# A change to a kernel

A Trainium2 kernel in raw Bass. Each change is traced through the code before it is run; then its result is given, and at the end why.

## The inputs

From the reference program:

~~~python
kernel_name = 'mk_macaron_d2_jaxref_r8_3252b5'
~~~

The reference program's inputs, by name, type and shape:

~~~text
L0_attn_x: float32 [16, 256, 128]
L0_attn_w_qkv: float32 [384, 128]
L0_attn_w_gated: float32 [128, 128]
L0_attn_w_proj: float32 [128, 128]
L0_attn_gn_weight: float32 [128]
L0_attn_gn_bias: float32 [128]
L0_ffn_rW1: float32 [128, 512]
L0_ffn_rb1: float32 [512]
L0_ffn_rW2: float32 [512, 512]
L0_ffn_rb2: float32 [512]
L0_ffn_rW3: float32 [512, 8]
L0_ffn_rb3: float32 [8]
L0_ffn_eW1: float32 [8, 128, 512]
L0_ffn_eb1: float32 [8, 512]
L0_ffn_eW2: float32 [8, 512, 128]
L0_ffn_eb2: float32 [8, 128]
L1_attn_w_qkv: float32 [384, 128]
L1_attn_w_proj: float32 [128, 128]
L1_attn_b_proj: float32 [128]
L1_ffn_wq: float32 [128, 128]
L1_ffn_wk: float32 [128, 128]
L1_ffn_wv: float32 [128, 128]
L1_ffn_wp: float32 [128, 128]
L1_ffn_wo: float32 [128, 128]
L1_ffn_ln1_g: float32 [128]
L1_ffn_ln1_b: float32 [128]
L1_ffn_ln2_g: float32 [128]
L1_ffn_ln2_b: float32 [128]
L1_ffn_sel_w: float32 [128, 32]
L1_ffn_keys: float32 [32, 128, 128]
L1_ffn_values: float32 [32, 128, 128]
~~~

## The kernel

This version passes the check below. Parts that the changes do not touch are left out, as marked.

~~~python
from contextlib import ExitStack
import numpy as np
import concourse.bass as bass
from concourse import mybir
F32 = mybir.dt.float32
F32R = mybir.dt.float32r
BF16 = mybir.dt.bfloat16
U32 = mybir.dt.uint32
ALU = mybir.AluOpType
ACT = mybir.ActivationFunctionType
AX = mybir.AxisListType
P = 128
B, T, C = 16, 256, 128
TT = T // P
H, HD = 16, 8
QUAD = 4
E0, HID, CAP = 8, 512, 40
KH = HID // P
E1, TOPK = 32, 4
# ... lines 20 to 25 stand in the diff
class Ring:
    def __init__(self, psum, filled, emptied, per, banks):
        self.psum, self.filled, self.emptied, self.per, self.banks = psum, filled, emptied, per, banks
    def nth(self, item, k):
        return item[0] * self.per + k + 1
    def bank(self, item, k):
        return self.psum[:, (item[1] * self.per + k) % self.banks, :]
    def done(self, item, k):
        return self.nth(item, k) + self.banks
class Pool_:
    def __init__(self, nc, ctx, tag):
        self.nc, self.ctx, self.tag, self.sems = nc, ctx, tag, []
        ctx.callback(self.clear)
    def clear(self):
        if self.sems:
            self.nc.clear_and_free_semaphores(self.sems)
            self.nc.all_engine_barrier()
    def sb(self, name, shape, dt=F32):
        return self.ctx.enter_context(self.nc.sbuf_tensor(f"{self.tag}_{name}", shape, dt))
    def ps(self, name, shape, dt=F32):
        return self.ctx.enter_context(self.nc.psum_tensor(f"{self.tag}_{name}", shape, dt))
    def sem(self, name):
        self.sems.append(self.nc.alloc_semaphore(f"{self.tag}_{name}"))
        return self.sems[-1]
def is_first(s, at=0):
# ... lines 51 to 53 left out
def before(item, n=1):
# ... lines 55 to 57 left out
def routed_ffn(nc, tag, x_sb, k, w):
    G, GT, NB = B // 2, 4, 4
    S = E0 * CAP
    SW, NW = 2 * CAP, E0 // 2
    XW = NB * CAP
    W = GT * P
    HR, KR = 4, 3
    x_g = x_sb[:, :, :].rearrange("p (g t) c -> p g t c", t=GT)
    with ExitStack() as ctx:
        a = Pool_(nc, ctx, tag)
        xn = a.sb("xn", [P, 2, GT, C])
        stats, mv = a.sb("stats", [P, GT, 6]), a.sb("mv", [P, GT, 2])
        veps, rstd = a.sb("veps", [P, GT]), a.sb("rstd", [P, GT])
        xt = a.sb("xt", [P, W])
# ... lines 72 to 79 left out
        mask = a.sb("mask", [P, GT, E0], BF16)
        off, pos = a.sb("off", [P, GT, E0]), a.sb("pos", [P, GT, E0])
        d = a.sb("d", [P, GT * E0, CAP])
        xd = a.sb("xd", [P, E0, NB, CAP])
# ... lines 84 to 90 stand in the diff
            group, q, e = s - 1, (s - 2) // 2, 4 * (s % 2)
            route, given, expert, closed = s < G, 0 <= group < G, 2 <= s < G + 2, s >= 4 and s % 2 == 0
            if s == 0:
                orders["ra"] += [("x", 0), ("h1", (0, 0)), ("h1", (0, 2))]
                orders["rv"] += [("h1", (0, 1)), ("h1", (0, 3))]
            if given:
                orders["rv"].append(("count", group))
# ... lines 98 to 135 left out
        block = ctx.enter_context(nc.Block())
# ... lines 137 to 139 left out
        def _(sp):
            if w.load is not None:
                w.load(sp)
                w.load_positions(sp)
# ... lines 144 to 711 left out
        self.psum, self.filled, self.emptied, self.banks = psum, filled, emptied, banks
        self.fills = fills
    def _place(self, it, name):
        s, par = it
# ... lines 716 to 720 left out
        at = present.index(name)
# ... lines 722 to 724 left out
    def bank(self, it, name):
        return self.psum[:, self._place(it, name)[1] % self.banks, :]
    def done(self, it, name):
        return self.nth(it, name) + self.banks
class Pipeline:
    LAST = B + 2
# ... lines 731 to 746 left out
def heads_of(v):
    def at(vm, par, t):
        whole = vm[:, par, t, :, :]
        return bass.AP(whole.tensor, whole.offset, [list(whole.ap[0]), [C + HD, QUAD], [QUAD * HD, H // QUAD], [1, HD]])
    return at(*v)
# ... lines 752 to 754 left out
USED = 6 * HD
BOUNCED, LANDED = 16 * 6, 16 * 2
def write_slots(sp, parts, scratch, bounced):
    slots = scratch.rearrange("u n c t -> u c n t")
    sp.dma_start(slots[0, :, 0:3, :], parts[:, 0, 0, :].unsqueeze(1).to_broadcast([P, 3, T])).then_inc(bounced, 16)
    sp.dma_start(slots[0, :, 3:5, :], parts[:, 1, 0, :].unsqueeze(1).to_broadcast([P, 2, T])).then_inc(bounced, 16)
    sp.dma_start(slots[0, :, 5:6, :], parts[:, 2:3, 0, :]).then_inc(bounced, 16)
    sp.dma_start(slots[1, :, 0:3, :], parts[:, 0:3, 1, :]).then_inc(bounced, 16)
    sp.dma_start(slots[1, :, 3:5, :], parts[:, 0:2, 1, :]).then_inc(bounced, 16)
    sp.dma_start(slots[1, :, 5:6, :], parts[:, 0:1, 1, :]).then_inc(bounced, 16)
class Bench:
    def __init__(self, psum, filled, emptied, order, banks=2):
        self.psum, self.filled, self.emptied, self.order, self.banks = psum, filled, emptied, order, banks
        self.place = {item: n for n, item in enumerate(order)}
        self.turn = {}
        for n, (name, i) in enumerate(order):
            self.turn[name, i] = 1 + sum(1 for other, _ in order[:n] if emptied[other] is emptied[name])
    def bank(self, name, i):
        return self.psum[:, self.place[name, i] % self.banks, :]
    def full(self, eng, name, i):
        eng.wait_ge(self.filled, self.place[name, i] + 1)
    def done(self, eng, name, i):
        eng.wait_ge(self.emptied[name], self.turn[name, i])
    def free(self, eng, name, i):
        if self.place[name, i] >= self.banks:
            self.done(eng, *self.order[self.place[name, i] - self.banks])
def stack_parts(sp, parts, scratch, qs, ks, parts_ready, bounced, stacked, passed, sr):
    def step(it, inner=False):
        i, par = it
# ... lines 784 to 799 left out
        for u, dst in enumerate((qs, ks)):
# ... lines 801 to 805 left out
def retention(nc, tag, x_sb, k, io):
    x_b = x_sb[:, :, :].rearrange("p (b t) c -> p b t c", t=TT)
    NS, DB, AR, SB, VB = 16, 3, 3, 5, 4
    LAST = B + 3
    with ExitStack() as ctx:
        a = Pool_(nc, ctx, tag)
        w0, wp = a.sb("w0", [P, 6, C]), a.sb("wp", [P, C])
        rope, causal, group = a.sb("rope", [P, 4, T]), a.sb("causal", [P, P]), a.sb("group", [P, P])
        gnw, gnb = a.sb("gnw", [P, 2]), a.sb("gnb", [P, 1])
        stats, mv = a.sb("stats", [P, TT, 6]), a.sb("mv", [P, TT, 2])
        veps, rstd = a.sb("veps", [P, TT]), a.sb("rstd", [P, TT])
        xn, xt = a.sb("xn", [P, TT, C]), a.sb("xt", [P, T])
        qp, kp = a.sb("qp", [P, 2, T]), a.sb("kp", [P, 2, T])
        qk, rest = a.sb("qk", [P, 2, T]), a.sb("rest", [P, 2, T])
        parts = a.sb("parts", [P, 2, 3, 2, T], BF16)
        qs, ks = k.qs, k.ks
        scratch = nc.dram_tensor(f"{tag}_scratch", (2, 2, 6, P, T), BF16, kind="Internal").ap()
        vm = a.sb("vm", [P, VB, TT, QUAD, C])
# ... lines 824 to 828 left out
        yn, gated = a.sb("yn", [P, T]), a.sb("gated", [P, T])
        ob = a.sb("ob", [P, TT, C])
        y_ps = a.ps("y", [P, 2, 512])
        sd, so = a.ps("sd", [P, DB, QUAD, P]), a.ps("so", [P, QUAD, P])
        order = []
# ... lines 834 to 836 left out
        desk_taken, desk_turned = a.sem("desk_taken"), a.sem("desk_turned")
        emptied = {name: desk_taken for name in ("xt", "o", "gm", "v", "gv", "g")}
        emptied.update(q=desk_turned, k=desk_turned)
        desk = Bench(a.ps("desk", [P, 2, 512]), a.sem("desk_filled"), emptied, order)
# ... lines 841 to 846 left out
        LOADS = 16 * 7
        block = ctx.enter_context(nc.Block())
        def batch(s, lag):
            return s - lag if 0 <= s - lag < B else None
        def at(s, n, slot):
            return batch(s, slot // NS) if n == slot % NS else None
        @block.sync
        def _(sp):
            for dst, src in ((w0[:, :, :], io["w0"].rearrange("p (n c) -> p n c", c=C)), (rope[:, :, :], io["rope"]),
                             (group[:, :], io["group"]), (gnw[:, 0:1], io["gnw"]), (causal[:, :], io["causal"]),
                             (gnb[:, :], io["gnb"]), (wp[:, :], io["w0p"])):
                sp.dma_start(dst, src).then_inc(loaded, 16)
            for i in range(B):
                par = i % 2
                sp.wait_ge(parts_ready, i + 1)
# ... lines 862 to 864 left out
                sp.wait_ge(bounced, (i + 1) * BOUNCED)
                if i:
                    sp.wait_ge(stacked, i * LANDED)
                for u, dst in enumerate((qs, ks)):
                    sp.dma_start(dst[0:USED, par, :, :].rearrange("s h t -> s (h t)"),
                                 scratch[par, u].rearrange("n (d h) t -> (n d) (h t)", h=H)).then_inc(stacked, 16)
            sp.wait_ge(stacked, B * LANDED)
        @block.tensor
        def _(pe):
            def scores(i, r, half):
                par, n = i % 2, (i * QUAD + r) * 2 + half
                if r == 0 and half == 0:
                    pe.wait_ge(stacked, (i + 1) * LANDED)
                if n >= DB:
                    pe.wait_ge(masked, n - DB + 1)
# ... lines 880 to 886 stand in the diff
                    return
                n = i * QUAD + r
                if n:
# ... lines 890 to 896 stand in the diff
                if r == 0:
                    desk.done(pe, "v", i)
                    if i >= 2:
                        pe.wait_ge(yn_ready, i - 1)
                pe.wait_ge(masked, 2 * n + 2)
                pe.wait_ge(copied, n + 1)
                for j in range(QUAD):
                    q = slice(j * QUAD * HD, (j + 1) * QUAD * HD)
# ... lines 905 to 910 left out
                mm.then_inc(av_done, 1)
            def project(s, n):
                i = at(s, n, 6)
                if i is not None:
                    pe.wait_ge(xn_ready, (i + 1) * TT)
# ... lines 916 to 987 left out
            def copy(dst, src):
                return nc.scalar.activation(dst, src, ACT.Copy)
# ... lines 990 to 1065 left out
            def measure(i):
                if i:
                    dve.wait_ge(xn_ready, i * TT)
                for t in range(TT):
                    nc.vector.bn_stats(stats[:, t, :], x_b[:, i, t, :]).then_inc(ln_stats, 1)
                dve.wait_ge(ln_stats, (i + 1) * TT)
                nc.vector.memset(k.idle, 0.0)
                for t in range(TT):
                    last = nc.vector.bn_aggr(mv[:, t, :], stats[:, t, :])
                last.then_inc(ln_aggr, 1)
# ... lines 1076 to 1207 left out
def positions_weights(nc, a, io, w):
    w.selw, w.ln = a.sb("selw", [P, E1]), a.sb("ln", [P, 4])
    w.ws = a.sb("ws", [ROWS, 2, H, C], BF16)
# ... lines 1211 to 1213 left out
    scratch = nc.dram_tensor("wp_scratch", (6, P, C), BF16, kind="Internal").ap()
    def load(sp):
# ... lines 1216 to 1222 left out
        for first, run in RUNS:
            for u in range(2):
                sp.dma_start(w.ws[first * HD:(first + run) * HD, u, :, :].rearrange("s h f -> s (h f)"),
                             slots_of(scratch[u], run, 2 * P * C, C)).then_inc(w.ws_stacked, 16)
        sp.wait_ge(w.small_loaded, w.small_count)
        sp.wait_ge(w.ws_stacked, STACKED)
    def split(dve):
        dve.wait_ge(w.wp_loaded, 16)
        nc.vector.tensor_copy(w.wp_parts[:, 0, :, :], w.wp[:, :, :]).then_inc(w.wp_split, 1)
        dve.wait_ge(w.wp_split, 1)
        nc.vector.tensor_tensor(w.wp_rest[:, :, :], w.wp[:, :, :], w.wp_parts[:, 0, :, :], ALU.subtract)\
            .then_inc(w.wp_split, 1)
        dve.wait_ge(w.wp_split, 2)
        nc.vector.tensor_copy(w.wp_parts[:, 1, :, :], w.wp_rest[:, :, :]).then_inc(w.wp_split, 1)
        dve.wait_ge(w.wp_split, 3)
        nc.vector.tensor_tensor(w.wp_parts[:, 2, :, :], w.wp_rest[:, :, :], w.wp_parts[:, 1, :, :], ALU.subtract)\
            .then_inc(w.wp_split, 1)
    w.load_positions, w.split_positions = load, split
def relative_ffn(nc, tag, x_sb, k, w, io):
    with ExitStack() as ctx:
        a = Pool_(nc, ctx, tag)
        x2t = a.sb("x2t", [P, B * TT, P])
        gates = a.sb("gates", [P, B * TT, E1])
# ... lines 1246 to 1252 stand in the diff
    SB = 2 if rel else 4
    NR, RRS, AHEAD, RAW = 16, 8, 5, 4
    TURN = 2 if rel else 3
    VALUES = TURN + 5
    with ExitStack() as ctx:
        a = Pool_(nc, ctx, tag)
        wq, wo = a.sb("wq", [P, 3, C]), a.sb("wo", [P, C])
        stats, mv = a.sb("stats", [P, TT, 6]), a.sb("mv", [P, TT, 2])
        veps, rstd = a.sb("veps", [P, TT]), a.sb("rstd", [P, TT])
        xn, xt = a.sb("xn", [P, TT, C]), a.sb("xt", [P, T])
        qk, rest = a.sb("qk", [P, 2, T]), a.sb("rest", [P, 2, T])
        parts = a.sb("parts", [P, 2, 3, 2, T], BF16)
        qs, ks = k.qs, k.ks
        scratch = nc.dram_tensor(f"{tag}_scratch", (2, 2, 6, P, T), BF16, kind="Internal").ap()
        vm = a.sb("vm", [P, 2, TT, QUAD, C])
        nm = a.sb("nm", [P, SB, 2])
        zs = a.sb("zs", [P, 2, TT, H])
        pr = a.sb("pr", [P, 4, 2, T])
        pts = a.sb("pts", [P, 2, TT, QUAD, T])
        rz, rz8, rzb = a.sb("rz", [P, TT, H]), a.sb("rz8", [P, TT, H, HD]), a.sb("rzb", [P, T])
        yn, ob = a.sb("yn", [P, T]), a.sb("ob", [P, TT, C])
        if rel:
            src = a.sb("src", [P, B, TT, C])
            pe_t, turn = yn, a.sb("turn", [P, 2, T])
# ... lines 1277 to 1288 left out
            bp = a.sb("bp", [P, C])
        sr = Ring(a.ps("sr", [P, SB, 512]), a.sem("sr_filled"), a.sem("sr_emptied"), NR, SB)
        tr = [Ring(a.ps(f"tr{e}", [P, 1, 512]), a.sem(f"tr{e}_filled"), a.sem(f"tr{e}_emptied"), NR // 2, 1)
              for e in range(2)]
        y_ps = a.ps("y", [P, 512])
        desk = Desk(a.ps("desk", [P, 1, 512]), a.sem("desk_filled"), a.sem("desk_emptied"),
                    [("rz", 3), ("v", 1), ("o", 3), ("xt", 0), ("qk", 0)] + ([("x2t", 3), ("sel", 3)] if rel else []), 1)
# ... lines 1296 to 1309 left out
        block = ctx.enter_context(nc.Block())
# ... lines 1311 to 1323 left out
        LOADS = 16 * (4 if rel else 3)
        @block.sync
        def _(sp):
            sp.dma_start(wq[:, :, :], io["w4" if rel else "w5"].rearrange("p (n c) -> p n c", c=C)).then_inc(loaded, 16)
            sp.dma_start(wo[:, :], io["w4p" if rel else "w5p"]).then_inc(loaded, 16)
            if rel:
                sp.dma_start(pe_t[:, :], io["pe"]).then_inc(loaded, 16)
                sp.dma_start(turn[:, :, :], io["turn"]).then_inc(loaded, 16)
            else:
                sp.dma_start(bp[:, :], io["b5p"].partition_broadcast(P)).then_inc(loaded, 16)
            stack_parts(sp, parts, scratch, qs, ks, parts_ready, bounced, stacked, passed, sr)
        @block.tensor
        def _(pe):
# ... lines 1337 to 1339 left out
            def relate(b, hs):
                if hs == 0:
                    pe.wait_ge(stacked, b[0] * LANDED + LANDED)
                pe.wait_ge(ur.emptied, ur.nth(b, hs))
# ... lines 1344 to 1350 stand in the diff
                r, jj, t = n // QUAD, n // 2 % 2, n % 2
                pe.wait_ge(sr.emptied, sr.nth(b, n))
                if rel and t == 0:
                    pe.wait_ge(rr_lo_ready, b[0] * H + n + 2)
# ... lines 1355 to 1361 stand in the diff
                        nc.tensor.matmul(out, rr_hi[at], pe_hi[:, :], start=False, stop=False)
                        nc.tensor.matmul(out, rr_hi[at], pe_lo[:, :], start=False, stop=False)
                        mm = nc.tensor.matmul(out, rr_lo[at], pe_hi[:, :], start=False, stop=True)
                mm.then_inc(sr.filled, 1)
            def turn_round(b, n):
                ring = tr[n % 2]
                pe.wait_ge(ring.emptied, ring.nth(b, n // 2))
                pe.wait_ge(sr.emptied, sr.done(b, n))
# ... lines 1370 to 1375 left out
            def values(b, r):
                for e in range(2):
                    pe.wait_ge(tr[e].emptied, tr[e].done(b, 2 * r + 1))
                if r == 0 and later_than(b, 1):
                    pe.wait_ge(yn_ready, b[0])
                for st in range(TT):
                    for j in range(QUAD):
                        q = slice(j * QUAD * HD, (j + 1) * QUAD * HD)
                        mm = nc.tensor.matmul(y_ps[q, 0:T], vm[:, b[1], st, r, q], pts[:, r % 2, st, j, :],
                                              start=(r == 0 and st == 0), stop=(r == QUAD - 1 and st == TT - 1),
                                              skip_group_check=True)
# ... lines 1387 to 1474 left out
            def copy(dst, src_):
                return nc.scalar.activation(dst, src_, ACT.Copy)
# ... lines 1477 to 1583 left out
            def measure(i, value, stats_, mv_, stats_sem, aggr_sem, used=None):
                if used is not None and not is_first(i):
                    dve.wait_ge(used, i)
                for t in range(TT):
                    nc.vector.bn_stats(stats_[:, t, :], value(t)).then_inc(stats_sem, 1)
                dve.wait_ge(stats_sem, i * TT + TT)
                nc.vector.memset(k.idle, 0.0)
                for t in range(TT):
                    last = nc.vector.bn_aggr(mv_[:, t, :], stats_[:, t, :])
                last.then_inc(aggr_sem, 1)
# ... lines 1594 to 1607 left out
            def maxima(b, n):
                dve.wait_ge(sr.filled, sr.nth(b, n))
                nc.vector.tensor_reduce(nm[:, n % SB, :], sr.bank(b, n).rearrange("p (x s) -> p x s", x=2), AX.X,
                                        ALU.max, negate=True).then_inc(nm_ready, 1)
# ... lines 1612 to 1781 left out
def mixture(nc, tag, x_sb, k, io, x2t, gates):
    G, GT, HB, RB, GB, SB = 8, 4, 4, 3, 2, 4
    LAG, W = 3, GT * P
# ... lines 1785 to 1788 left out
        full = a.sb("full", [P, SB, CHUNK, P])
# ... lines 1790 to 1797 left out
        yt = a.sb("yt", [P, W])
        scratch = nc.dram_tensor(f"{tag}_gates", (2, E1, W), F32, kind="Internal").ap()
        hr, y_ps = a.ps("hr", [P, HB, 512]), a.ps("y", [P, 2, 512])
        turned, gturned = a.ps("turned", [P, 512]), a.ps("gturned", [P, 512])
# ... lines 1802 to 1807 left out
        block = ctx.enter_context(nc.Block())
# ... lines 1809 to 1980 left out
def constants(nc, a, cst):
# ... lines 1982 to 1984 left out
    half = a.sb("half", [P, 24])
    k.idle = a.sb("idle", [P, 1])[:, :]
    k.ident = table[:, 0:P]
# ... lines 1988 to 1990 left out
    k.gather = table[:, 2 * P + CAP + E0 + E1:2 * P + CAP + 2 * E0 + E1]
    k.tri_bf, k.ones_bf = bf[:, 0:P], bf[:, P:2 * P]
    k.eps, k.minus_half, k.minus_one = half[:, 0:8], half[:, 8:16], half[:, 16:24]
# ... lines 1994 to 2000 stand in the diff
        a = Pool_(nc, ctx, "load")
        table_in, zeroed = a.sem("table_in"), a.sem("zeroed")
        x_t, first = x.rearrange("b (t p) c -> p (b t) c", p=P), 4
        block = ctx.enter_context(nc.Block())
        @block.sync
        def _(sp):
            sp.dma_start(k.table[:, :], k.source).then_inc(table_in, 16)
            sp.dma_start(x_sb[:, 0:first, :], x_t[:, 0:first, :]).then_inc(k.x_first, 16)
            w.load_router(sp)
            sp.dma_start(x_sb[:, first:, :], x_t[:, first:, :]).then_inc(k.x_rest, 16)
        @block.vector
        def _(dve):
            nc.vector.memset(k.ones_bf, 1.0).then_inc(k.loaded, 1)
            nc.vector.memset(k.eps, EPS).then_inc(k.loaded, 1)
            nc.vector.memset(k.minus_half, -0.5).then_inc(k.loaded, 1)
            nc.vector.memset(k.minus_one, -1.0).then_inc(k.loaded, 1)
            dve.wait_ge(table_in, 16)
            nc.vector.tensor_copy(k.tri_bf, k.table[:, P:2 * P]).then_inc(k.loaded, 1)
            dve.sem_inc(k.loaded, 1)
        @block.gpsimd
        def _(pool):
            for n, (tile, rows) in enumerate(((w.ws, slice(32, 64)), (w.ws, slice(64, ROWS)))):
                nc.gpsimd.memset(tile[rows, :, :, :].rearrange("p a h t -> p (a h t)"), 0.0).then_inc(zeroed, 1)
                pool.wait_ge(zeroed, n + 1)
# ... lines 2025 to 2028 left out
        block = ctx.enter_context(nc.Block())
        @block.sync
        def _(sp):
            sp.dma_start(out.rearrange("b (t p) c -> p (b t) c", p=P), x_sb[:, :, :]).then_inc(stored, 16)
            sp.wait_ge(stored, 16)
# ... lines 2034 to 2049 left out
        for dst, src in ((w.rw1, io["rW1"]), (w.rb1[:, :], io["rb1"]), (w.rw2, io["rW2"]),
                         (w.rb2[:, :], io["rb2"]), (w.rw3_in[:, :, :], io["rW3"]),
                         (w.rb3[:, :], io["rb3"].partition_broadcast(P))):
            sp.dma_start(dst, src).then_inc(w.router_loaded, 16)
    def load(sp):
        for dst, src in ((w.ew1[:, :, :], io["eW1"]), (w.eb1[:, :, :], io["eb1"]), (w.eb2[:, :], io["eb2"]),
                         (w.ew2[:, :, :, :], io["eW2"])):
# ... lines 2057 to 2061 left out
def program(nc, io, stages=(1, 2, 3, 4, 5, 6)):
    with ExitStack() as ctx:
        a = Pool_(nc, ctx, "all")
        x_sb = a.sb("x", [P, B * TT, C])
# ... lines 2066 to 2085 left out
def shape_tables():
    i = np.arange(P)
    cst = np.concatenate([np.eye(P), (i[:, None] < i[None, :]).astype(float), np.tile(np.arange(CAP), (P, 1)),
                          np.tile(np.arange(E0), (P, 1)), np.tile(np.arange(E1), (P, 1)),
                          (i[:, None] % 32 == np.arange(E0)[None, :]).astype(float)], 1)
    half = np.arange(0, HD, 2)
# ... lines 2092 to 2094 left out
    rope = np.stack([np.cos(freq) * scale, np.sin(freq) * scale * sign, np.cos(freq) / scale,
                     np.sin(freq) / scale * sign])
    gamma = (1.0 - 2.0 ** (-5.0 - np.arange(H)))[None, :, None, None]
    power = (np.arange(T) - T // 2)[None, None, None, :]
    rope = np.repeat(rope.transpose(2, 0, 1), H, 0).reshape(HD, H, 4, T)
    rope = np.concatenate([rope[:, :, 0:2] * gamma ** power * HD ** -0.5, rope[:, :, 2:4] * gamma ** -power], 2).reshape(P, 4, T)
    causal = (i[:, None] <= i[None, :]).astype(float)
    group = np.kron(np.eye(H), np.full((HD, HD), 1.0 / HD))
    w = 1.0 / 10000.0 ** (np.arange(0, C, 2) / C)
    ang = w[:, None] * np.arange(T)[None, :]
# ... lines 2105 to 2115 stand in the diff
    out = {
        "x": v["L0_attn_x"],
        "rW1": v["L0_ffn_rW1"], "rb1": col(v["L0_ffn_rb1"]),
        "rW2": v["L0_ffn_rW2"].reshape(KH, P, HID).transpose(1, 0, 2), "rb2": col(v["L0_ffn_rb2"]),
        "rW3": v["L0_ffn_rW3"].reshape(KH, P, E0).transpose(1, 0, 2), "rb3": v["L0_ffn_rb3"],
        "eW1": v["L0_ffn_eW1"].transpose(1, 0, 2),
        "eb1": v["L0_ffn_eb1"].reshape(E0, KH, P).transpose(2, 0, 1),
        "eW2": v["L0_ffn_eW2"].reshape(E0, KH, P, C).transpose(2, 0, 1, 3), "eb2": v["L0_ffn_eb2"].T,
# ... lines 2124 to 2130 stand in the diff
        "ln": np.stack([v["L1_ffn_ln1_g"], v["L1_ffn_ln1_b"], v["L1_ffn_ln2_g"], v["L1_ffn_ln2_b"]], 1),
        "selw": v["L1_ffn_sel_w"], "keys": v["L1_ffn_keys"].transpose(1, 0, 2),
        "values": v["L1_ffn_values"].transpose(1, 0, 2),
# ... lines 2134 to 2139 left out
    arrays, io = {}, {}
    for name, a in {**layouts(inputs), **shape_tables()}.items():
        arrays[f"in_{name}"] = np.ascontiguousarray(a)
        io[name] = nc.dram_tensor(f"in_{name}", a.shape, mybir.dt.from_np(a.dtype), kind="ExternalInput").ap()
# ... lines 2144 to 2146 left out
~~~

## The check

Each version is built for the chip and then run in the instruction-level simulator with its race detector on. The run must end, and the outputs must be finite and agree with the reference within bounds. A version can fail by a data race, a semaphore race, a deadlock, NaN or inf, wrong values, a read of memory that it has not written, or a refusal by the build. The simulator fills memory that was never written with NaN and refuses most reads of bytes that still belong to an earlier tile.

## Change 1, to the kernel above

~~~diff
--- before.py
+++ after.py
@@ -20,6 +20,7 @@
 EPS = 1e-5
 SLOTS = 6
 ROWS = 96
+KROWS = ROWS + 3 * H // 2
 QSLOT = (0, 0, 0, 1, 1, 2)
 KSLOT = (0, 1, 2, 0, 1, 0)
 RUNS = ((0, 3), (3, 2), (5, 1))
@@ -84,7 +85,7 @@
         hh = w.shared[:, 0:HR * KH * XW].rearrange("p (e j s) -> p e j s", e=HR, j=KH)
         eot = a.sb("eot", [P, NB, E0, CAP])
         eos, own = a.sb("eos", [ROWS, NB, NW, C]), a.sb("gts", [ROWS, GT, NW, P])
-        stack = [k.qs[:, n, :, :].rearrange("p h t -> p (h t)").bitcast(F32) for n in range(2)]
+        stack = [k.qs[0:ROWS, n, :, :].rearrange("p h t -> p (h t)").bitcast(F32) for n in range(2)]
         gts = [stack[0].rearrange("p (t v c) -> p t v c", t=GT, v=NW), own, stack[1].rearrange("p (t v c) -> p t v c", t=GT, v=NW)]
         orders = {"ra": [], "rv": [], "ea": [], "ev": []}
         for s in range(G + 3):
@@ -880,7 +881,7 @@
                 block_ = slice(half * P, (half + 1) * P)
                 for j in range(QUAD):
                     h = j * QUAD + r
-                    mm = nc.tensor.matmul(sd[:, n % DB, j, :], ks[:, par, h, block_], qs[:, par, h, block_], start=True,
+                    mm = nc.tensor.matmul(sd[:, n % DB, j, :], ks[0:ROWS, par, h, block_], qs[0:ROWS, par, h, block_], start=True,
                                           stop=True)
                 mm.then_inc(sd_filled, 1)
                 if half:
@@ -890,7 +891,7 @@
                     pe.wait_ge(copied, n)
                 for j in range(QUAD):
                     h = j * QUAD + r
-                    mm = nc.tensor.matmul(so[:, j, :], ks[:, par, h, 0:P], qs[:, par, h, P:T], start=True, stop=True)
+                    mm = nc.tensor.matmul(so[:, j, :], ks[0:ROWS, par, h, 0:P], qs[0:ROWS, par, h, P:T], start=True, stop=True)
                 mm.then_inc(so_filled, 1)
             def values(i, r):
                 n = i * QUAD + r
@@ -1246,7 +1247,430 @@
         softmax_attention(nc, f"{tag}a", x_sb, k, io, w, x2t, gates)
         mixture(nc, f"{tag}m", x_sb, k, io, x2t, gates)
 def plain_attention(nc, tag, x_sb, k, io):
-    softmax_attention(nc, tag, x_sb, k, io)
+    x_b = x_sb[:, :, :].rearrange("p (b t) c -> p b t c", t=TT)
+    NS, NB, VB, SB, PB = 16, 3, 4, 2, 3
+    SCORES, TURNED = 2 * NS, 3 * NS + 2
+    HALF = H // 2
+    TOP = 3 * HALF
+    MOVED = 16
+    LAST = B + 3
+    with ExitStack() as ctx:
+        a = Pool_(nc, ctx, tag)
+        wq, wo, bp = a.sb("wq", [P, 3, C]), a.sb("wo", [P, C]), a.sb("bp", [P, C])
+        stats, mv = a.sb("stats", [P, TT, 6]), a.sb("mv", [P, TT, 2])
+        veps, rstd = a.sb("veps", [P, TT]), a.sb("rstd", [P, TT])
+        xn, xt = a.sb("xn", [P, TT, C]), a.sb("xt", [P, T])
+        qk, rest = a.sb("qk", [P, 2, T]), a.sb("rest", [P, 2, T])
+        parts = a.sb("parts", [P, 2, 3, 2, T], BF16)
+        q3, k3 = a.sb("q3", [KROWS, H, T], BF16), a.sb("k3", [KROWS, H, T], BF16)
+        scratch = nc.dram_tensor(f"{tag}_scratch", (2, 2, 6, P, T), BF16, kind="Internal").ap()
+        vm = a.sb("vm", [P, VB, TT, QUAD, C])
+        nm, pick = a.sb("nm", [P, 2, TT, HALF]), a.sb("pick", [P, HALF])
+        b1, b2 = a.sb("b1", [P, TT, HALF], BF16), a.sb("b2", [P, TT, HALF], BF16)
+        r1, mf = a.sb("r1", [P, TT, HALF]), a.sb("mf", [P, 2, TT, P])
+        mrow = a.sb("mrow", [TOP, 2, T], BF16)
+        pts = a.sb("pts", [P, 2, TT, QUAD, T])
+        y_sb, rz, yn, ynt = a.sb("y_sb", [P, 2, T]), a.sb("rz", [P, 2, 2 * QUAD, 2]), a.sb("yn", [P, TT, C]), a.sb("ynt", [P, T])
+        ob = a.sb("ob", [P, TT, C])
+        sr, st = a.ps("sr", [P, SB, 512]), a.ps("st", [P, PB, 512])
+        y_ps = a.ps("y", [P, 512])
+        order = []
+        for s in range(LAST + 1):
+            order += [(name, s - lag) for name, lag in (("m1", 3), ("xt", 0), ("v", 0), ("yt", 4), ("qk", 0), ("yb", 4), ("m0", 2),
+                                                       ("o", 4)) if 0 <= s - lag < B]
+        desk_taken, yn_ready = a.sem("desk_taken"), a.sem("yn_ready")
+        emptied = {name: desk_taken for name in ("m0", "m1", "xt", "v", "qk", "yb", "o")}
+        emptied["yt"] = yn_ready
+        desk = Bench(a.ps("desk", [P, 2, 512]), a.sem("desk_filled"), emptied, order)
+        (loaded, wq_scaled, vm_zero, ones_set, third_clear, ln_stats, ln_aggr, ln_veps, ln_rstd, xn_ready, rest0, part1,
+         parts_ready, bounced, stacked, sr_filled, nm_ready, split, mf_clear, st_filled, pr_ready, av_done, y_copied,
+         rz_ready, bias_added, x_done) = [a.sem(n) for n in (
+             "loaded wq_scaled vm_zero ones_set third_clear ln_stats ln_aggr ln_veps ln_rstd xn_ready rest0 part1 "
+             "parts_ready bounced stacked sr_filled nm_ready split mf_clear st_filled pr_ready av_done y_copied "
+             "rz_ready bias_added x_done").split()]
+        moved = [a.sem(f"moved{n}") for n in range(2)]
+        LOADS = 16 * 4
+        block = ctx.enter_context(nc.Block())
+        def queries(i):
+            return k.qs[:, i % NB, :, :] if i % NB < 2 else q3[:, :, :]
+        def keys(i):
+            return k.ks[:, i % NB, :, :] if i % NB < 2 else k3[:, :, :]
+        def batch(s, lag):
+            return s - lag if 0 <= s - lag < B else None
+        def at(s, n, slot):
+            return batch(s, slot // NS) if n == slot % NS else None
+        @block.sync
+        def _(sp):
+            sp.dma_start(wq[:, :, :], io["w5"].rearrange("p (n c) -> p n c", c=C)).then_inc(loaded, 16)
+            sp.dma_start(wo[:, :], io["w5p"]).then_inc(loaded, 16)
+            sp.dma_start(bp[:, :], io["b5p"].partition_broadcast(P)).then_inc(loaded, 16)
+            sp.dma_start(pick[:, :], io["pick"]).then_inc(loaded, 16)
+            def move(i, half):
+                desk.done(sp, f"m{half}", i)
+                if i:
+                    sp.wait_ge(moved[half], i * MOVED)
+                sp.dma_start(queries(i)[ROWS:KROWS, half * HALF:(half + 1) * HALF, :],
+                             mrow[0:TOP, half, :].unsqueeze(1).to_broadcast([TOP, HALF, T])).then_inc(moved[half], 16)
+            for s in range(B + 3):
+                if 0 <= s - 3 < B:
+                    move(s - 3, 1)
+                if 0 <= s - 2 < B:
+                    move(s - 2, 0)
+                if s < B:
+                    if s >= 1:
+                        sp.wait_ge(stacked, s * LANDED)
+                    sp.wait_ge(parts_ready, s + 1)
+                    write_slots(sp, parts[:, s % 2], scratch[s % 2], bounced)
+                    if s == 2:
+                        sp.wait_ge(third_clear, 4)
+                    if s >= NB:
+                        sp.wait_ge(st_filled, (s - NB + 1) * NS)
+                    sp.wait_ge(bounced, (s + 1) * BOUNCED)
+                    for u, dst in enumerate((queries(s), keys(s))):
+                        sp.dma_start(dst[0:USED, :, :].rearrange("s h t -> s (h t)"),
+                                     scratch[s % 2, u].rearrange("n (d h) t -> (n d) (h t)", h=H)).then_inc(stacked, 16)
+            sp.wait_ge(stacked, B * LANDED)
+            for half in range(2):
+                sp.wait_ge(moved[half], B * MOVED)
+        @block.tensor
+        def _(pe):
+            def scores(i, n):
+                r, jj, t = n // QUAD, n // 2 % 2, n % 2
+                g = i * NS + n
+                if n == 0:
+                    pe.wait_ge(stacked, (i + 1) * LANDED)
+                if g >= SB:
+                    pe.wait_ge(nm_ready, g - SB + 1)
+                for x in range(2):
+                    h = QUAD * r + 2 * jj + x
+                    mm = nc.tensor.matmul(sr[:, g % SB, x * T:(x + 1) * T], queries(i)[0:ROWS, h, t * P:(t + 1) * P],
+                                          keys(i)[0:ROWS, h, :], start=True, stop=True)
+                mm.then_inc(sr_filled, 1)
+            def turned(i, m):
+                r, jj, t = m // QUAD, m // 2 % 2, m % 2
+                g = i * NS + m
+                if g == 0:
+                    pe.wait_ge(ones_set, 6)
+                if m % (NS // 2) == 0:
+                    pe.wait_ge(moved[m * 2 // NS], (i + 1) * MOVED)
+                if g >= PB:
+                    pe.wait_ge(pr_ready, g - PB + 1)
+                for x in range(2):
+                    h = QUAD * r + 2 * jj + x
+                    mm = nc.tensor.matmul(st[:, g % PB, x * T:(x + 1) * T], keys(i)[0:KROWS, h, t * P:(t + 1) * P],
+                                          queries(i)[0:KROWS, h, :], start=True, stop=True)
+                mm.then_inc(st_filled, 1)
+            def values(i, r):
+                if r == 0:
+                    desk.done(pe, "v", i)
+                    if i:
+                        pe.wait_ge(y_copied, i)
+                pe.wait_ge(pr_ready, i * NS + (r + 1) * QUAD)
+                for t in range(TT):
+                    for j in range(QUAD):
+                        q = slice(j * QUAD * HD, (j + 1) * QUAD * HD)
+                        mm = nc.tensor.matmul(y_ps[q, r // 2 * T:(r // 2 + 1) * T], vm[:, i % VB, t, r, q], pts[:, r % 2, t, j, :],
+                                              start=(r == 0 and t == 0), stop=(r == QUAD - 1 and t == TT - 1),
+                                              skip_group_check=True)
+                mm.then_inc(av_done, 1)
+            def project(s, n):
+                for half in range(2):
+                    i = at(s, n, SCORES + 11 + half * 8)
+                    if i is not None:
+                        name = f"m{half}"
+                        pe.wait_ge(split, (2 * i + half) * 6 + 6)
+                        desk.free(pe, name, i)
+                        for t in range(TT):
+                            mm = nc.tensor.transpose(desk.bank(name, i)[:, t * P:(t + 1) * P], mf[:, half, t, :], k.ident)
+                        mm.then_inc(desk.filled, 1)
+                i = at(s, n, 4)
+                if i is not None:
+                    pe.wait_ge(xn_ready, (i + 1) * TT)
+                    desk.free(pe, "xt", i)
+                    bank = desk.bank("xt", i)
+                    for t in range(TT):
+                        mm = nc.tensor.transpose(bank[:, t * P:(t + 1) * P], xn[:, t, :], k.ident)
+                    mm.then_inc(desk.filled, 1)
+                i = at(s, n, 6)
+                if i is not None:
+                    if i == 0:
+                        pe.wait_ge(loaded, LOADS)
+                    desk.done(pe, "xt", i)
+                    desk.free(pe, "v", i)
+                    bank = desk.bank("v", i)
+                    for t in range(TT):
+                        mm = nc.tensor.matmul(bank[:, t * P:(t + 1) * P], xt[:, t * P:(t + 1) * P], wq[:, 2, :],
+                                              start=True, stop=True)
+                    mm.then_inc(desk.filled, 1)
+                i = at(s, n, TURNED + 21)
+                if i is not None:
+                    pe.wait_ge(y_copied, i + 1)
+                    desk.free(pe, "yt", i)
+                    bank = desk.bank("yt", i)
+                    for hf in range(2):
+                        for t in range(TT):
+                            o = (hf * TT + t) * P
+                            mm = nc.tensor.transpose(bank[:, o:o + P], y_sb[:, hf, t * P:(t + 1) * P], k.ident)
+                    mm.then_inc(desk.filled, 1)
+                i = at(s, n, 8)
+                if i is not None:
+                    if i == 0:
+                        pe.wait_ge(wq_scaled, 1)
+                    desk.free(pe, "qk", i)
+                    bank = desk.bank("qk", i)
+                    for u in range(2):
+                        mm = nc.tensor.matmul(bank[:, u * T:(u + 1) * T], wq[:, u, :], xt[:, :], start=True, stop=True)
+                    mm.then_inc(desk.filled, 1)
+                i = at(s, n, TURNED + 24)
+                if i is not None:
+                    pe.wait_ge(yn_ready, i + 1)
+                    desk.free(pe, "yb", i)
+                    bank = desk.bank("yb", i)
+                    for t in range(TT):
+                        mm = nc.tensor.transpose(bank[:, t * P:(t + 1) * P], yn[:, t, :], k.ident)
+                    mm.then_inc(desk.filled, 1)
+                i = at(s, n, TURNED + 27)
+                if i is not None:
+                    desk.done(pe, "yb", i)
+                    desk.free(pe, "o", i)
+                    bank = desk.bank("o", i)
+                    for t in range(TT):
+                        mm = nc.tensor.matmul(bank[:, t * P:(t + 1) * P], ynt[:, t * P:(t + 1) * P], wo[:, :],
+                                              start=True, stop=True)
+                    mm.then_inc(desk.filled, 1)
+            pe.wait_ge(k.loaded, k.loaded_count)
+            for s in range(LAST + 1):
+                for n in range(NS):
+                    i = batch(s, 2)
+                    if i is not None:
+                        scores(i, n)
+                    project(s, n)
+                    for m in range(NS):
+                        i = at(s, n, TURNED + m)
+                        if i is not None:
+                            turned(i, m)
+                    for r in range(QUAD):
+                        i = at(s, n, TURNED + 6 + 4 * r)
+                        if i is not None:
+                            values(i, r)
+        @block.scalar
+        def _(act):
+            def copy(dst, src):
+                return nc.scalar.activation(dst, src, ACT.Copy)
+            def exponentials(i, m):
+                r, jj, t = m // QUAD, m // 2 % 2, m % 2
+                g, R = i * NS + m, i * QUAD + r
+                act.wait_ge(st_filled, g + 1)
+                if m % QUAD == 0 and R >= 2:
+                    act.wait_ge(av_done, R - 1)
+                nc.scalar.activation(pts[:, r % 2, t, 2 * jj:2 * jj + 2, :].rearrange("p x t -> p (x t)"), st[:, g % PB, :],
+                                     ACT.Exp).then_inc(pr_ready, 1)
+            def pick_rows():
+                act.wait_ge(loaded, LOADS)
+                for n, tile in enumerate((k.ks[ROWS:KROWS, 0, :, :], k.ks[ROWS:KROWS, 1, :, :], k3[ROWS:KROWS, :, :])):
+                    for half in range(2):
+                        copy(tile[:, half * HALF:(half + 1) * HALF, :],
+                             pick[ROWS:KROWS, :].unsqueeze(2).to_broadcast([TOP, HALF, T])).then_inc(ones_set, 1)
+            def small(s, n):
+                for half in range(2):
+                    i = at(s, n, SCORES + 12 + half * 8)
+                    if i is not None:
+                        desk.full(act, f"m{half}", i)
+                        if i:
+                            act.wait_ge(moved[half], i * MOVED)
+                        copy(mrow[0:TOP, half, :], desk.bank(f"m{half}", i)[0:TOP, 0:T]).then_inc(desk_taken, 1)
+                i = at(s, n, 5)
+                if i is not None:
+                    desk.full(act, "xt", i)
+                    if i:
+                        desk.full(act, "qk", i - 1)
+                    copy(xt[:, :], desk.bank("xt", i)[:, 0:T]).then_inc(desk_taken, 1)
+                i = at(s, n, TURNED + 19)
+                if i is not None:
+                    act.wait_ge(av_done, (i + 1) * QUAD)
+                    if i:
+                        desk.full(act, "yt", i - 1)
+                    copy(y_sb[:, :, :].rearrange("p h t -> p (h t)"), y_ps[:, :]).then_inc(y_copied, 1)
+                i = at(s, n, 7)
+                if i is not None:
+                    desk.full(act, "v", i)
+                    if i == 0:
+                        act.wait_ge(vm_zero, 3)
+                    if i >= VB:
+                        act.wait_ge(av_done, (i - VB + 1) * QUAD)
+                    for t in range(TT):
+                        last = copy(heads_of((vm, i % VB, t)),
+                                    desk.bank("v", i)[:, t * P:(t + 1) * P].rearrange("p (j r d) -> p r j d", r=QUAD, d=HD))
+                    last.then_inc(desk_taken, 1)
+                i = at(s, n, 9)
+                if i is not None:
+                    desk.full(act, "qk", i)
+                    if i:
+                        act.wait_ge(rest0, i)
+                    if i >= 2:
+                        act.wait_ge(bounced, (i - 1) * BOUNCED)
+                    copy(parts[:, i % 2, 0, :, :], desk.bank("qk", i).rearrange("p (u t) -> p u t", u=2))
+                    copy(qk[:, :, :].rearrange("p u t -> p (u t)"), desk.bank("qk", i)).then_inc(desk_taken, 1)
+                    if i == 1:
+                        pick_rows()
+                i = at(s, n, TURNED + 25)
+                if i is not None:
+                    desk.full(act, "yb", i)
+                    if i:
+                        desk.full(act, "o", i - 1)
+                    copy(ynt[:, :], desk.bank("yb", i)[:, 0:T]).then_inc(desk_taken, 1)
+                i = at(s, n, TURNED + 28)
+                if i is not None:
+                    desk.full(act, "o", i)
+                    if i:
+                        act.wait_ge(x_done, i)
+                    copy(ob[:, :, :].rearrange("p t c -> p (t c)"), desk.bank("o", i)[:, 0:T]).then_inc(desk_taken, 1)
+            for s in range(LAST + 1):
+                for n in range(NS):
+                    small(s, n)
+                    for m in range(NS):
+                        i = at(s, n, TURNED + 1 + m)
+                        if i is not None:
+                            exponentials(i, m)
+        @block.vector
+        def _(dve):
+            def measure(i):
+                if i:
+                    dve.wait_ge(xn_ready, i * TT)
+                for t in range(TT):
+                    nc.vector.bn_stats(stats[:, t, :], x_b[:, i, t, :]).then_inc(ln_stats, 1)
+                dve.wait_ge(ln_stats, (i + 1) * TT)
+                nc.vector.memset(k.idle, 0.0)
+                for t in range(TT):
+                    last = nc.vector.bn_aggr(mv[:, t, :], stats[:, t, :])
+                last.then_inc(ln_aggr, 1)
+            def maxima(i, n):
+                r, jj, t = n // QUAD, n // 2 % 2, n % 2
+                g, q = i * NS + n, 2 * i + r // 2
+                dve.wait_ge(sr_filled, g + 1)
+                if n % (NS // 2) == 0 and q >= 2:
+                    dve.wait_ge(split, (q - 2) * 6 + 3)
+                at_ = r % 2 * QUAD + 2 * jj
+                nc.vector.tensor_reduce(nm[:, r // 2, t, at_:at_ + 2], sr[:, g % SB, :].rearrange("p (x s) -> p x s", x=2), AX.X,
+                                        ALU.max, negate=True).then_inc(nm_ready, 1)
+            def divide(i):
+                desk.full(dve, "yt", i)
+                if i:
+                    desk.full(dve, "yb", i - 1)
+                bank = desk.bank("yt", i).rearrange("p (h g c) -> p h g c", h=2, c=QUAD * HD)
+                for hf in range(2):
+                    last = nc.vector.reciprocal(rz[:, hf, :, :], bank[:, hf, :, 16 * (1 - hf):16 * (1 - hf) + 2])
+                last.then_inc(rz_ready, 1)
+                dve.wait_ge(rz_ready, i + 1)
+                for hf in range(2):
+                    last = nc.vector.tensor_tensor(
+                        yn[:, :, :].rearrange("p t (j c) -> p (t j) c", c=QUAD * HD)[:, :, 16 * hf:16 * hf + 16]
+                        .rearrange("p g (r d) -> p g r d", d=HD),
+                        bank[:, hf, :, 16 * hf:16 * hf + 16].rearrange("p g (r d) -> p g r d", d=HD),
+                        rz[:, hf, :, :].unsqueeze(3).to_broadcast([P, 2 * QUAD, 2, HD]), ALU.mult)
+                last.then_inc(yn_ready, 1)
+            def clear_values():
+                nc.vector.memset(vm[:, :, :, :, :].rearrange("p v t r c -> p (v t r c)"), 0.0).then_inc(vm_zero, 1)
+                dve.wait_ge(vm_zero, 1)
+                whole = vm[:, :, :, :, :]
+                for first in (16, 2 * C):
+                    nc.vector.memset(bass.AP(whole.tensor, whole.offset + first, [list(whole.ap[0]), [QUAD * C, VB * TT], [C + 1, 2],
+                                                                                 [QUAD * HD, QUAD]]), 1.0).then_inc(vm_zero, 1)
+            def clear_third():
+                for tile in (q3, k3):
+                    for rows in (slice(32, 64), slice(64, ROWS)):
+                        nc.vector.memset(tile[rows, :, :].rearrange("p s t -> p (s t)").bitcast(F32), 0.0).then_inc(third_clear, 1)
+            def small(s, n):
+                i = at(s, n, TURNED + 22)
+                if i is not None:
+                    divide(i)
+                i = at(s, n, 11)
+                if i is not None:
+                    dve.wait_ge(rest0, i + 1)
+                    nc.vector.tensor_copy(parts[:, i % 2, 1, :, :], rest[:, :, :]).then_inc(part1, 1)
+                    if i == 1:
+                        clear_third()
+                i = at(s, n, -NS + 12)
+                if i is not None:
+                    measure(i)
+            dve.wait_ge(k.loaded, k.loaded_count)
+            measure(0)
+            nc.vector.memset(mf[:, :, :, :].rearrange("p h t c -> p (h t c)"), 0.0).then_inc(mf_clear, 1)
+            clear_values()
+            dve.wait_ge(loaded, LOADS)
+            nc.vector.tensor_scalar(wq[:, 0, :], wq[:, 0, :], float(np.float32(HD ** -0.5)), None, ALU.mult)\
+                .then_inc(wq_scaled, 1)
+            for s in range(LAST + 1):
+                for n in range(NS):
+                    for u in range(NS):
+                        i = at(s, n, SCORES + 1 + u)
+                        if i is not None:
+                            maxima(i, u)
+                    small(s, n)
+        @block.gpsimd
+        def _(pool):
+            def normal(i):
+                pool.wait_ge(ln_aggr, i + 1)
+                nc.gpsimd.tensor_tensor(veps[:, :], mv[:, :, 1], k.eps[:, 0:TT], ALU.add).then_inc(ln_veps, 1)
+                pool.wait_ge(ln_veps, i + 1)
+                nc.gpsimd.tensor_tensor(rstd[:, :], veps[:, :], k.minus_half[:, 0:TT], ALU.pow).then_inc(ln_rstd, 1)
+                pool.wait_ge(ln_rstd, i + 1)
+                if i:
+                    desk.full(pool, "xt", i - 1)
+                for t in range(TT):
+                    nc.gpsimd.tensor_scalar(xn[:, t, :], x_b[:, i, t, :], mv[:, t, 0:1], rstd[:, t:t + 1], ALU.subtract,
+                                            ALU.mult).then_inc(xn_ready, 1)
+            def split_maxima(i, half):
+                q = 2 * i + half
+                pool.wait_ge(nm_ready, i * NS + (half + 1) * (NS // 2))
+                if i:
+                    desk.full(pool, f"m{half}", i - 1)
+                whole = nm[:, half, :, :]
+                first, second, third = (mf[:, half, :, n * HALF:(n + 1) * HALF] for n in range(3))
+                nc.gpsimd.tensor_copy(b1[:, :, :], whole).then_inc(split, 1)
+                pool.wait_ge(split, q * 6 + 1)
+                nc.gpsimd.tensor_tensor(r1[:, :, :], whole, b1[:, :, :], ALU.subtract).then_inc(split, 1)
+                pool.wait_ge(split, q * 6 + 2)
+                nc.gpsimd.tensor_tensor(first, whole, r1[:, :, :], ALU.subtract).then_inc(split, 1)
+                nc.gpsimd.tensor_copy(b2[:, :, :], r1[:, :, :]).then_inc(split, 1)
+                pool.wait_ge(split, q * 6 + 4)
+                nc.gpsimd.tensor_tensor(third, r1[:, :, :], b2[:, :, :], ALU.subtract).then_inc(split, 1)
+                pool.wait_ge(split, q * 6 + 5)
+                nc.gpsimd.tensor_tensor(second, r1[:, :, :], third, ALU.subtract).then_inc(split, 1)
+            def small(s, n):
+                for half in range(2):
+                    i = at(s, n, SCORES + 9 + half * 8)
+                    if i is not None:
+                        if i == 0 and half == 0:
+                            pool.wait_ge(mf_clear, 1)
+                        split_maxima(i, half)
+                i = at(s, n, 10)
+                if i is not None:
+                    desk.done(pool, "qk", i)
+                    nc.gpsimd.tensor_tensor(rest[:, :, :], qk[:, :, :], parts[:, i % 2, 0, :, :], ALU.subtract)\
+                        .then_inc(rest0, 1)
+                i = at(s, n, 12)
+                if i is not None:
+                    pool.wait_ge(part1, i + 1)
+                    nc.gpsimd.tensor_tensor(parts[:, i % 2, 2, :, :], rest[:, :, :], parts[:, i % 2, 1, :, :],
+                                            ALU.subtract).then_inc(parts_ready, 1)
+                i = at(s, n, -NS + 13)
+                if i is not None:
+                    normal(i)
+                i = at(s, n, TURNED + 29)
+                if i is not None:
+                    desk.done(pool, "o", i)
+                    if i == 0:
+                        pool.wait_ge(loaded, LOADS)
+                    nc.gpsimd.tensor_tensor(ob[:, :, :], ob[:, :, :], bp[:, :].unsqueeze(1).to_broadcast([P, TT, C]), ALU.add)\
+                        .then_inc(bias_added, 1)
+                    pool.wait_ge(bias_added, i + 1)
+                    nc.gpsimd.tensor_tensor(x_b[:, i, :, :], x_b[:, i, :, :], ob[:, :, :], ALU.add).then_inc(x_done, 1)
+            pool.wait_ge(k.loaded, k.loaded_count)
+            normal(0)
+            for s in range(LAST + 1):
+                for n in range(NS):
+                    small(s, n)
 def softmax_attention(nc, tag, x_sb, k, io, w=None, x2t_all=None, gates=None):
     rel = w is not None
     x_b = x_sb[:, :, :].rearrange("p (b t) c -> p b t c", t=TT)
@@ -1344,7 +1768,7 @@
                 out = ur.bank(b, hs)
                 h = head_at(hs)
                 for u in range(2):
-                    mm = nc.tensor.matmul(out[:, u * T:(u + 1) * T], w.ws[:, u, h, :], qs[:, b[1], h, :],
+                    mm = nc.tensor.matmul(out[:, u * T:(u + 1) * T], w.ws[:, u, h, :], qs[0:ROWS, b[1], h, :],
                                           start=True, stop=True)
                 mm.then_inc(ur.filled, 1)
             def scores(b, n):
@@ -1355,7 +1779,7 @@
                 for x in range(2):
                     h = (2 * jj + x) * QUAD + r
                     out = sr.bank(b, n)[:, x * T:(x + 1) * T]
-                    mm = nc.tensor.matmul(out, qs[:, b[1], h, t * P:(t + 1) * P], ks[:, b[1], h, :],
+                    mm = nc.tensor.matmul(out, qs[0:ROWS, b[1], h, t * P:(t + 1) * P], ks[0:ROWS, b[1], h, :],
                                           start=True, stop=not rel)
                     if rel:
                         at = (slice(None), (n - t + x) % RRS, slice(t * P, (t + 1) * P))
@@ -1994,7 +2418,7 @@
     k.table, k.bf, k.half, k.source = table, bf, half, cst
     k.loaded, k.loaded_count = a.sem("loaded"), 6
     k.x_first, k.x_rest = a.sem("x_first"), a.sem("x_rest")
-    k.qs, k.ks = a.sb("qs", [ROWS, 2, H, T], BF16), a.sb("ks", [ROWS, 2, H, T], BF16)
+    k.qs, k.ks = a.sb("qs", [KROWS, 2, H, T], BF16), a.sb("ks", [KROWS, 2, H, T], BF16)
     return k
 def load_x(nc, k, x, x_sb, w):
     with ExitStack() as ctx:
@@ -2105,11 +2529,12 @@
     pe = np.concatenate([np.sin(ang), np.cos(ang)], 0)
     turn = np.stack([np.tile(np.cos(ang), (2, 1)), np.concatenate([np.sin(ang), -np.sin(ang)], 0)], 1)
     f = lambda v: np.ascontiguousarray(v, np.float32)
-    return {"cst": f(cst), "rope": f(rope), "causal": f(causal), "group": f(group), "pe": f(pe), "turn": f(turn)}
+    return {"cst": f(cst), "rope": f(rope), "causal": f(causal), "group": f(group), "pe": f(pe), "turn": f(turn), "pick": f(i[:, None] % (H // 2) == np.arange(H // 2)[None, :])}
 def layouts(v):
     v = {n: np.asarray(a) for n, a in v.items()}
     swap = np.arange(C) ^ 1
     dh = np.arange(C).reshape(H, HD).T.reshape(-1)
+    dr = np.arange(C).reshape(QUAD, QUAD, HD).transpose(2, 1, 0).reshape(-1)
     qkv0 = v["L0_attn_w_qkv"].reshape(3, C, C)
     qkv1 = v["L1_attn_w_qkv"].reshape(3, C, C)
     col = lambda a: a.reshape(-1, P).T
@@ -2124,7 +2549,7 @@
         "w0": np.concatenate([qkv0[0][dh].T, qkv0[0][swap][dh].T, qkv0[1][dh].T, qkv0[1][swap][dh].T, v["L0_attn_w_gated"].T,
                               qkv0[2].T], 1),
         "w0p": v["L0_attn_w_proj"].T, "gnw": col(v["L0_attn_gn_weight"]), "gnb": col(v["L0_attn_gn_bias"]),
-        "w5": np.concatenate([qkv1[0][dh].T, qkv1[1][dh].T, qkv1[2].T], 1), "w5p": v["L1_attn_w_proj"].T,
+        "w5": np.concatenate([qkv1[0][dr].T, qkv1[1][dr].T, qkv1[2].T], 1), "w5p": v["L1_attn_w_proj"].T,
         "b5p": v["L1_attn_b_proj"],
         "w4": np.concatenate([v["L1_ffn_wq"][:, dh], v["L1_ffn_wk"][:, dh], v["L1_ffn_wv"]], 1), "w4p": v["L1_ffn_wo"],
         "wp": np.stack([v["L1_ffn_wp"].T[dh], np.roll(v["L1_ffn_wp"], C // 2, 0).T[dh]], 1),
~~~

### Trace

1. Hunks in order.
- `KROWS` = 96 + 24 = 120.
- `routed_ffn` views `k.qs[0:ROWS]`; the retention `scores` and `so` matmuls, `relate` and the relative `scores` slice `0:ROWS`.
- `plain_attention` gets its own body: tiles `q3`, `k3`, `vm` (4 slots), `nm`, `mf`, `mrow`, `pts`, `y_sb`, `pick`; PSUM `sr` 2, `st` 3, `y` 1, `desk` 2; about thirty semaphores.
- `k.qs`/`k.ks` grow to 120 rows.
- `pick` is added to the tables and `w5` is reordered by `dr`.

2. Space. PSUM is 2+3+1+2 = 8 banks, exactly the eight the Trainium skill gives. In SBUF the extra 24 rows cost no bytes per partition. The new stage holds about 71 KiB (`vm` 16384, `pts` 16384, `q3`+`k3` 16384, `parts` 6144, the rest small). The relative stage's printed tiles (`x2t`, `src`, `pts`, `vm`, `pr`, `gates` and others) exceed that, so no refusal is visible.

3. Do old readers meet unwritten rows 96..119? Every printed old read of `qs`/`ks` is cut to `0:ROWS`. The lines that clear rows 48..95 are left out and unchanged. For `q3`/`k3`, `clear_third` zeroes 32:64 and 64:96, and `sp.wait_ge(third_clear, 4)` at s=2 precedes the DMA into 0:48. Rows 96:120 of all three key tiles come from six ACT copies, with `pe.wait_ge(ones_set, 6)` at g=0. Query rows come from `move`, under `moved[...]`. All 120 contracted rows are written first.

4. Is the maximum paired with the right head? Slot h = 4r+2jj+x. `nm[:, r//2, t, r%2*4+2jj+x]` is half h//8, index h%8. `mf` columns n*8+h%8 transpose to desk rows 0..23, then `mrow`, then query rows 96+8n+h%8. Since 96%8 = 0, `pick` row 96+8n+c selects column c. The result is score plus negated maximum. `first` = whole-r1 = b1 and `second` = r1-third = b2, both exact in bf16; the third part rounds negligibly.

5. Layout. `dr` reshapes to [j,r,d] and transposes to [d,r,j], so projected partition = d*16 + 4r + j, which the `(d h)` view reads. `vm` puts head (j,r) at columns 32j+8r. The ones go to r=0 column 16, r=1 column 17 (step C+1), r=2 column 0, r=3 column 1. `divide` reads 16:18 for hf=0 and 0:2 for hf=1, and writes `yn` at 32j+16hf+8r'+d. That is original channel order, matching the unchanged `w5p`.

6. Does the y accumulation keep its bits? `start` holds at r=0, t=0 only, on columns 0:256 of each quadrant. The zero region is the whole bank on that quadrant, so the r=2, t=0 write to 256:512 overwrites, then adds. Each j has its own quadrant and first clear. `stop` is marked only on the second half, but the skill says `last_mm` has no effect, and `skip_group_check=True` is passed. The next batch waits on `y_copied`.

7. Desk order. PE fills at n: m1 51→3, xt 4, v 6, yt 71→7, qk 8, yb 74→10, m0 43→11, o 77→13; this is the `order` list. ACT takes at m1 4, xt 5, v 7, qk 9, yb 11, m0 12, o 14: the same order without yt, which DVE releases by `yn_ready`. So every `desk_taken` turn belongs to its item. For full rounds `free` looks back two: xt→o, v→m1, yt→xt, qk→v, yb→yt, m0→qk, o→yb, m1→m0, each released at an earlier slot. In round 0 the list is xt, v, qk, and at s=16 it is m1, yt, yb, m0, o; the look-back stays behind.

8. Rings. `scores` g waits for `nm_ready` g-1, so maxima g-2 has left the bank. `turned` g waits for `pr_ready` g-2, so exponential g-3 is finished. `pts`: at R=2, `av_done` ≥ 1 means values 0 has finished reading slot 0. `vm`: i=4 waits for `av_done` 4, batch 0 whole. `nm`: q=2 waits for `split` ≥ 3, the third Pool op, the last to read `whole`.

9. Can that 3 be met by the `b2` copy rather than by the `first` subtraction? Both are issued without a wait between. The skill describes the GpSimd queue as strict FIFO per Q7, with completion requiring all eight cores; each core handles its own partitions in order, so the later op cannot have all cores done before the earlier. The increments arrive in issue order.

10. The third query buffer. Batch 3 reuses batch 0's: SP waits `st_filled` ≥ 16 before stacking, after all `turned(0)`, and `scores(0)` is earlier on PE. `move(3, ·)` comes later on SP, so rows 96:120 are free too. Each `move` waits for the previous one's full 16 before issue. `mrow` is rewritten only after `moved[half]` ≥ 16i. `stacked` and `bounced` are awaited at full totals before more DMAs join.

11. Could SP's order deadlock? In iteration s it blocks on `turned(s-3,15)`, PE slot 16s+17. That needs `move(s-3,1)`, issued at the head of the same iteration, and `move(s-3,0)`, one iteration earlier. `turned(s-2,0)` at 16s+18 needs `move(s-2,0)`, also before the stack. Scores of s start at 16s+32. Last trips: s=18 issues `move(15,1)`, and slot 79 at s=19 adds batch 15. No cycle appears.

12. Same timeline on the others. `values(i,r)` at 56+4r needs exponential 4r+3 at 54+4r. `y_sb` at 69 follows values at 68; yt 71, divide 72, yb 74, ynt 75, o 77, ob 78, add 79. Each of these waits points to an earlier slot.

13. Reuse of small tiles. `xt` waits for qk(i-1), `xn` for xt(i-1), `y_sb` for yt(i-1), `yn`/`rz` for yb(i-1), `ynt` for o(i-1), `ob` for `x_done`. `parts` waits for `bounced` of i-2 and `rest0`. `r1` is rewritten after `split` q*6+1, past the prior half's sixth op. `mf` waits for the previous fill of its half. The initial `mf_clear` is awaited once by Pool.

14. Operands. ACT starts at partition 96 on both sides; DVE memsets start at 32 and 64 over 32 rows; Pool touches SBUF only; `divide` takes one PSUM input per op. PE rows 0:120 start at 0.

15. Weighing. No step ends in a fault. The riskiest new access is the 120-row `turned` read of the rotating query buffers, closed by `pe.wait_ge(moved[m * 2 // NS], (i + 1) * MOVED)` together with SP's `st_filled` wait. Some doubt remains about left-out row clearing and the tight desk schedule. The forecast is that the version passes.

Verdict before the run: it passes the check (chance of passing: 81 in 100).

### Result

The version passed the check. It also gave the right result on a Trainium2 chip.

## Why change 1 passed

A near version deadlocked:

~~~text
DeadlockException: Deadlock detected!
simulate(): machine quiescent with 25 timeline(s) still parked — deadlock:
  core 0 I-28192: parked on SemWait { wait: SyncWait { sync_type: semaphore, id: 123, ant_name: Some("a5_parts_ready"), wait_mode: sem_ge_imm, wait_value: Some(1), wait_reg: None }, receive_overhead_ns: 0 }
  core 0 I-28492: parked on SemWait { wait: SyncWait { sync_type: semaphore, id: 120, ant_name: Some("a5_xn_ready"), wait_mode: sem_ge_imm, wait_value: Some(4), wait_reg: None }, receive_overhead_ns: 12 }
[cut]
~~~

From that version to this one:

~~~diff
--- before.py
+++ after.py
@@ -1589,6 +1589,4 @@
                     dve.wait_ge(rest0, i + 1)
                     nc.vector.tensor_copy(parts[:, i % 2, 1, :, :], rest[:, :, :]).then_inc(part1, 1)
-                    if i == 0:
-                        clear_values()
                     if i == 1:
                         clear_third()
@@ -1599,4 +1597,5 @@
             measure(0)
             nc.vector.memset(mf[:, :, :, :].rearrange("p h t c -> p (h t c)"), 0.0).then_inc(mf_clear, 1)
+            clear_values()
             dve.wait_ge(loaded, LOADS)
             nc.vector.tensor_scalar(wq[:, 0, :], wq[:, 0, :], float(np.float32(HD ** -0.5)), None, ALU.mult)\
~~~

The start-up order is where it breaks most easily. ACT's first `v` copy, slot 7 of s=0, holds `act.wait_ge(vm_zero, 3)`. DVE now calls `clear_values()` before its slot loop: one full memset, a wait on it, then two memsets of ones, three increments in all. DVE needs nothing from ACT's slot work to reach it, so ACT is released.

The near version called `clear_values()` in DVE's slot 11, behind `dve.wait_ge(rest0, i + 1)`. `rest0` comes from Pool at slot 10, after `desk.done(pool, "qk", i)`; ACT releases `qk` at slot 9, behind its slot 7 wait. So ACT waited on DVE, DVE on Pool, Pool on ACT. That cycle is read from the code; the message prints other waiters. `a5_parts_ready` at 1 is likely SP, since Pool stops before its slot 12. `a5_xn_ready` at 4 is likely PE's `xt` fill for batch 1, since `normal(1)` is at Pool's slot 13.

The deciding rule comes from the code: engine queues run in order, and no increment may lie behind a wait that depends on it. The chip run of the final version was right; the near version on a chip is not run.

The trace in hindsight. The forecast was right. Steps 7, 8, 10 and 12 carry most of it: desk turns, ring waits, buffer rotation and slot order recount correctly, as do step 2's 71 KiB and step 11's slots 16s+17 and 16s+18.

There is a gap: steps 11 and 12 looked for a cycle without naming `vm_zero` or the place of `clear_values()`, the wait on which the near version stopped.

Step 3 rested on left-out lines for clearing rows 48 to 95 of `qs` and `ks`. The result settles that doubt and step 15's about the desk schedule, for the simulator and for the chip run made.

To carry over. When one-time initialisation is placed in a software-pipelined slot loop, follow the waits of the first consumer and of the initialising engine through every other engine at batch 0, and check that the initialiser does not sit behind work that its own consumer must release.
